# A change to a kernel

A Trainium2 kernel in raw Bass. Each change is traced through the code before it is run; then its result is given, and at the end why.

## The inputs

From the reference program:

~~~python
kernel_name = 'mk_conv_seq_d4_conv_nhwc256_ffa9a0'
~~~

The reference program's inputs, by name, type and shape:

~~~text
x: float32 [2, 64, 64, 256]
L0_conv_Wq: float32 [256, 256]
L0_conv_Wk: float32 [256, 256]
L0_conv_Wv1: float32 [256, 256]
L0_conv_Wv2: float32 [256, 256]
L0_conv_Wo: float32 [256, 256]
L0_conv_ln_agg_g: float32 [256]
L0_conv_ln_agg_b: float32 [256]
L0_conv_W1: float32 [256, 512]
L0_conv_b1: float32 [512]
L0_conv_W2: float32 [512, 256]
L0_conv_b2: float32 [256]
L0_conv_ln_out_g: float32 [256]
L0_conv_ln_out_b: float32 [256]
L1_conv_ln_gamma: float32 [256]
L1_conv_ln_beta: float32 [256]
L1_conv_w_q: float32 [256, 256]
L1_conv_b_q: float32 [256]
L1_conv_w_k: float32 [256, 256]
L1_conv_b_k: float32 [256]
L1_conv_w_v: float32 [256, 256]
L1_conv_b_v: float32 [256]
L1_conv_w_p: float32 [256, 256]
L1_conv_b_p: float32 [256]
L2_conv_Wq: float32 [256, 256]
L2_conv_Wk: float32 [256, 256]
L2_conv_Wv1: float32 [256, 256]
L2_conv_Wv2: float32 [256, 256]
L2_conv_Wo: float32 [256, 256]
L2_conv_ln_agg_g: float32 [256]
L2_conv_ln_agg_b: float32 [256]
L2_conv_W1: float32 [256, 512]
L2_conv_b1: float32 [512]
L2_conv_W2: float32 [512, 256]
L2_conv_b2: float32 [256]
L2_conv_ln_out_g: float32 [256]
L2_conv_ln_out_b: float32 [256]
L3_conv_kernel: float32 [3, 3, 256]
~~~

## The kernel

This version passes the check below. Parts that the changes do not touch are left out, as marked.

~~~python
from contextlib import ExitStack
import numpy as np
import concourse.bass as bass
from concourse import mybir
F32 = mybir.dt.float32
F32R = mybir.dt.float32r
ALU = mybir.AluOpType
ACT = mybir.ActivationFunctionType
AX_X = mybir.AxisListType.X
AX_XY = mybir.AxisListType.XY
P = 128
B, N, E, H = 2, 64, 256, 8
D = E // H
# ... lines 14 to 16 left out
R = P // D
# ... lines 18 to 26 left out
TOK = N * N
# ... lines 28 to 30 left out
    def __init__(self, half, odd, per=2):
        self.half, self.odd, self.per = half, odd, per
# ... lines 33 to 45 left out
CREDIT = 96
def after(step, per=1, nth=None):
    return step.number * per + (per if nth is None else nth) + CREDIT
def slot_after(step, dmas=1):
    return (step.pair + 1) * (16 * dmas) + CREDIT
def credit(nc, sems):
    with nc.Block() as block:
        @block.gpsimd
        def _(pool):
            for sem in sems:
                pool.sem_inc(sem, CREDIT)
# ... lines 57 to 59 left out
        def _(pool):
            for sem in sems:
                pool.sem_clear(sem)
def settle(eng, sem):
    eng.sem_inc(sem, 1)
def inverse_root(eng, lib, variance, root, to, tmp, sem, step):
    lib.reciprocal(to, root).then_inc(sem, 1)
    eng.wait_ge(sem, after(step, 5, 1))
    lib.tensor_tensor(tmp, to, to, ALU.mult).then_inc(sem, 1)
    eng.wait_ge(sem, after(step, 5, 2))
    lib.tensor_tensor(tmp, tmp, variance, ALU.mult).then_inc(sem, 1)
    eng.wait_ge(sem, after(step, 5, 3))
    lib.tensor_scalar(tmp, tmp, -0.5, 1.5, ALU.mult, ALU.add).then_inc(sem, 1)
    eng.wait_ge(sem, after(step, 5, 4))
    lib.tensor_tensor(to, to, tmp, ALU.mult).then_inc(sem, 1)
    eng.wait_ge(sem, after(step, 5))
def high_part(lib, to, of):
    return lib.tensor_copy(to, of)
def triangle_layer(nc, consts, x, w, out, name):
    with ExitStack() as ctx:
# ... lines 80 to 83 left out
        psum = ctx.enter_context(nc.psum_tensor(f"{name}_psum", [P, 8, BANK], F32))
# ... lines 85 to 91 left out
        scores = sb("scores", [P, R * N, N])
        scores_i = scores[:, :, :].rearrange("p (r i) l -> p r i l", r=R)
        neg_max = sb("neg_max", [P, R * N])[:, :]
        neg_max_i = neg_max.rearrange("p (r i) -> p r i", r=R)
        work = sb("work", [P, 15744])
        at = [0]
        def part(n):
            at[0] += n
            assert at[0] <= 15744
            return work[:, at[0] - n:at[0]]
        x_row = [part(2 * E).rearrange("p (t c) -> p t c", t=2) for _ in range(2)]
        x_col = [part(2 * E).rearrange("p (t c) -> p t c", t=2) for _ in range(2)]
# ... lines 104 to 112 stand in the diff
        v1_diag = part(E * 32)
        prod_d = [part(CU * N) for _ in range(2)]
        prod_p = [part(CU * N) for _ in range(2)]
        a_sb = [part(HPOOL * N) for _ in range(2)]
        probs = part(2 * R * N)
        x_pair, x_res, x_pairT, hn, hT, on = (part(E) for _ in range(6))
        o_sb = part(REGIONS * P).rearrange("p (k i j) -> p k i j", k=REGIONS, i=2)
        reluT = part(F)
        small = sb("small", [P, 80])
        sums = [small[:, 16 + 8 * k:24 + 8 * k] for k in range(2)]
# ... lines 123 to 131 left out
        with nc.Block() as block:
            @block.sync
            def _(sp):
                for dst, src in ((wv1, w["Wv1"]), (w1, w["W1"]), (w2, w["W2"])):
                    sp.dma_start(dst[:, :, :], src.rearrange("(k p) n -> p k n", p=P)).then_inc(weights_in, 16)
                wo_rows = w["Wo"].rearrange("(k q g) n -> g q k n", k=REGIONS, g=4)
                for g in range(4):
                    for i in range(2):
                        rows = slice(32 * g + 16 * i, 32 * g + 16 * i + 16)
                        sp.dma_start(wo[rows, :, :], wo_rows[g]).then_inc(weights_in, 16)
                for dst, src in ((agg_g, w["ln_agg_g"]), (agg_b, w["ln_agg_b"]), (b1, w["b1"]), (b2, w["b2"])):
                    sp.dma_start(dst[:, :], src.rearrange("(k p) -> p k", p=P), allow_slow_non_contiguous=True).then_inc(weights_in, 16)
                for dst, src in ((out_g, w["ln_out_g"]), (out_b, w["ln_out_b"])):
                    sp.dma_start(dst[:, :], src.rearrange("(a n) -> a n", a=1).to_broadcast([P, E])).then_inc(weights_in, 16)
            @block.tensor
            def _(pe):
                pe.wait_ge(weights_in, 16 * WEIGHTS)
                for f in range(FC):
                    for k in range(KC):
                        mm = nc.tensor.matmul(psum[:, 0, f:f + 1], w1[:, k, f * P:f * P + P], b2[:, k:k + 1],
                                              start=(k == 0), stop=(k == KC - 1))
                mm.then_inc(b1_mm, 1)
            @block.vector
            def _(dve):
                for i in range(2):
                    ins = nc.vector.tensor_reduce(row_mask[:, i:i + 1],
                                                  eye.rearrange("p (g i q) -> p i g q", g=4, i=2)[:, i], AX_XY, ALU.add)
                ins.then_inc(mask_made, 1)
                dve.wait_ge(b1_mm, 1)
                nc.vector.tensor_tensor(b1[:, :], b1[:, :], psum[:, 0, 0:FC], ALU.subtract).then_inc(b1_made, 1)
                nc.vector.tensor_tensor(agg_b[:, :], agg_b[:, :], b2[:, :], ALU.add).then_inc(b_made, 1)
# ... lines 163 to 170 stand in the diff
                 "probs_ready", "a_mm", "a_copy", "d_ready", "p_ready", "unit_mm",
                 "o_copy", "wo_mm", "h0_ready", "stats1", "mean1", "stats2",
                 "mean2", "root", "rstd", "hn_ready", "hT_mm", "hT_copy", "w1_mm",
                 "relu_ready", "w2_mm", "on_ready", "scaled", "out_ready", "out_stored",
                 "settled", "sp_settled")
        s = {k: sem(k) for k in names}
        credit(nc, s.values())
        rows_in, cols_in = (s["rows_in0"], s["rows_in1"]), (s["cols_in0"], s["cols_in1"])
        with nc.Fori(0, B) as b:
            def group_steps(eng, body):
                half = b * (GROUPS // 2)
                body(Step(half, -1), None)
                for g in range(2):
                    body(Step(half, g), (0, g))
                with eng.Fori(0, GROUPS // 2 - 2) as i:
                    for u in range(2):
                        body(Step(half + i, 2 + u), (i, 2 + u))
                for g in (GROUPS - 2, GROUPS - 1):
                    body(Step(half, g), (0, g))
            with nc.Block() as block:
                t_bank, qk_bank = (0, 1), (2, 3)
                v2_psum = psum[:, 4, :].rearrange("p (a n) -> p a n", a=2)
                s_psum = psum[:, 6:8, :].rearrange("p a n -> p (a n)")
                @block.sync
                def _(sp):
                    def load(g, i):
                        sp.wait_ge(s["xT_mm"], after(g - 2))
                        for t in range(2):
                            sp.dma_start(x_row[g.slot][:, t, :],
                                         x_toks[bass.ds(b, 1), bass.ds(i * 2 + t, 1)].rearrange("a s p c -> p (a s c)")
                                         ).then_inc(rows_in[g.slot], 16)
                            for j in range(2):
                                sp.dma_start(x_col[g.slot][N * j:N * j + N, t, :],
                                             x_cols[bass.ds(b, 1), bass.ds(i * 2 + t, 1), j].rearrange("a s r c -> r (a s c)")
                                             ).then_inc(cols_in[g.slot], 16)
                    half = b * (GROUPS // 2)
                    load(Step(half, 0), 0)
                    for dst, src in ((wq, w["Wq"]), (wk, w["Wk"]), (wv2, w["Wv2"])):
                        sp.dma_start(dst, src.rearrange("(k p) n -> p k n", p=P)).then_inc(s["qkv_in"], 16)
                    load(Step(half, 1), 1)
                    with sp.Fori(0, GROUPS // 2 - 1) as i:
                        for u in range(2):
# ... lines 213 to 221 stand in the diff
                        nxt = g + 1
                        if where is None or g.odd < GROUPS - 1:
                            pe.wait_ge(rows_in[nxt.slot], slot_after(nxt, 2))
                            pe.wait_ge(cols_in[nxt.slot], slot_after(nxt, 4))
                            pe.wait_ge(s["rowT_copy"], after(nxt - 1))
                            pe.wait_ge(s["colT_copy"], after(nxt - 1))
                            for bank, src in ((t_bank[0], x_row[nxt.slot]), (t_bank[1], x_col[nxt.slot])):
                                for k in range(KC):
                                    for t in range(2):
                                        c = (k * 2 + t) * P
                                        mm = nc.tensor.transpose(psum[:, bank, c:c + P], src[:, t, k * P:k * P + P], eye)
                            mm.then_inc(s["xT_mm"], 1)
                        if where is not None:
                            pe.wait_ge(s["v2_copy"], after(g - 1))
                            for a in range(2):
                                for k in range(KC):
                                    mm = nc.tensor.matmul(v2_psum[:, a, :], colT[g.slot][:, k, a * P:(a + 1) * P],
                                                          wv2[:, k, :], start=(k == 0), stop=(k == KC - 1))
                            mm.then_inc(s["v2_mm"], 1)
                        if where is None or g.odd < GROUPS - 1:
                            if where is None:
                                pe.wait_ge(s["qkv_in"], (b + 1) * 48 + CREDIT)
# ... lines 244 to 251 stand in the diff
                                    for k in range(KC):
                                        mm = nc.tensor.matmul(psum[:, bank, t * 2 * P:(t + 1) * 2 * P],
                                                              wt[:, k, t * P:t * P + P], src[:, k],
                                                              start=(k == 0), stop=(k == KC - 1))
# ... lines 256 to 270 stand in the diff
                def _(act):
                    def body(g, where):
                        nxt = g + 1
                        if where is None or g.odd < GROUPS - 1:
                            act.wait_ge(s["xT_mm"], after(nxt))
                            act.wait_ge(s["qk_mm"], after(nxt - 1))
                            nc.scalar.activation(rowT[:, :, :], psum[:, t_bank[0], :].rearrange("p (k n) -> p k n", k=KC),
                                                 ACT.Copy).then_inc(s["rowT_copy"], 1)
                        if where is not None:
                            i, u = where
                            act.wait_ge(s["v2_mm"], after(g))
                            for odd in range(2):
                                of = v2_psum[N * odd:N * odd + N, :, :]
                                for twice in range(2):
                                    rows = slice(N * twice, N * twice + N)
                                    to = v2[rows, :, bass.ds((i * 2 + u) * 4, 4)].rearrange("p n (a b) -> p b n a", b=2)[:, odd]
                                    ins = nc.scalar.activation(to, of.rearrange("p a n -> p n a"), ACT.Copy)
                            ins.then_inc(s["v2_copy"], 1)
                        if where is None or g.odd < GROUPS - 1:
                            act.wait_ge(s["qk_mm"], after(nxt))
                            act.wait_ge(s["scores_mm"], after(nxt - 2))
# ... lines 292 to 312 stand in the diff
                    def body(g, where):
                        nxt = g + 1
                        if where is None or g.odd < GROUPS - 1:
                            dve.wait_ge(s["xT_mm"], after(nxt))
                            dve.wait_ge(s["v2_mm"], after(nxt - 2))
                            nc.vector.tensor_copy(colT[nxt.slot], psum[:, t_bank[1], :].rearrange("p (k n) -> p k n", k=KC)
                                                  ).then_inc(s["colT_copy"], 1)
                        if where is not None and where[1] > 0:
# ... lines 321 to 335 stand in the diff
                        nc.vector.tensor_reduce(group_max, scores[:, :, bass.ds((i * 2 + u) * 4, 4)], AX_X, ALU.max
                                                ).then_inc(s["group_max"], 1)
                        dve.wait_ge(s["group_max"], after(g))
                        nc.vector.tensor_tensor(neg_max, neg_max, group_max, ALU.max).then_inc(s["maxima"], 1)
                    def after_maxima(g):
                        return g.number + 2 * b + 2 + CREDIT
                    nc.vector.memset(neg_max, float(np.finfo(np.float32).min)).then_inc(s["maxima"], 1)
                    group_steps(dve, body)
# ... lines 344 to 346 left out
                    nc.vector.tensor_scalar(neg_max, neg_max, -1.0 / float(np.sqrt(D)), None, ALU.mult
# ... lines 348 to 351 left out
            ND, NPL = len(ORDINAL["D"]), len(ORDINAL["P"])
            LOW = P
            LAST_LOW = ORDINAL["D"][LOW // CU - 1]
            A, OW, T, V, Y, X, Z = (0, 1), 2, 3, 4, 5, 6, 7
# ... lines 356 to 360 left out
            def first_channel(u):
                e = UNITS[u]
                return (0 if e == "D" else HD * D) + ORDINAL[e].index(u) * CU
            def pair_steps(eng, body):
# ... lines 365 to 370 left out
                with eng.Fori(0, HALF - 2) as i:
# ... lines 372 to 375 left out
            def single_steps(eng, body):
# ... lines 377 to 382 left out
                with eng.Fori(2, PAIRS - 2) as n:
# ... lines 384 to 386 left out
            def after_root(n, nth=5, per=5):
                return (n.number + b - 1) * per + nth + CREDIT
# ... lines 389 to 395 left out
            with nc.Block() as block:
                @block.sync
                def _(sp):
                    def load_pair(m, i):
                        sp.wait_ge(s["pairT_mm"], after(m - 1))
                        sp.dma_start(x_pair, x_toks[bass.ds(b, 1), bass.ds(i, 1)].rearrange("a s p c -> p (a s c)")
                                     ).then_inc(s["pair_in"], 16)
                    def load_res(m, i):
                        sp.wait_ge(s["h0_ready"], after(m - 1))
                        sp.dma_start(x_res, x_toks[bass.ds(b, 1), bass.ds(i, 1)].rearrange("a s p c -> p (a s c)")
                                     ).then_inc(s["res_in"], 16)
                    def store(m, i):
                        sp.wait_ge(s["out_ready"], after(m))
                        sp.dma_start(out_toks[bass.ds(b, 1), bass.ds(i, 1)].rearrange("a s p c -> p (a s c)"),
# ... lines 410 to 428 left out
                def _(pe):
                    def unit(n, u):
                        if UNITS[u] == "D":
                            k = ORDINAL["D"].index(u)
# ... lines 433 to 451 left out
                    def body(n, prep, units, dense, last, i):
# ... lines 453 to 488 left out
                        if prep:
                            pe.wait_ge(s["probs_ready"], after(nxt))
                            a_bank = psum[:, T, :].rearrange("p (t r j) -> p t r j", t=2, r=R)
                            for r in range(R):
# ... lines 493 to 520 left out
                def _(act):
                    def body(n, prep, units, dense, last, i):
                        nxt, prv, old = n + 1, n - 1, n - 2
                        if last:
                            act.wait_ge(s["w1_mm"], after(old))
                            act.wait_ge(s["w2_mm"], after(old - 1))
                            for f in range(FC):
                                ins = nc.scalar.activation(reluT[:, f * P:f * P + P], psum[:, Z, f * P:f * P + P],
                                                           ACT.Relu, bias=b1[:, f:f + 1])
                            ins.then_inc(s["relu_ready"], 1)
                        if prep:
                            act.wait_ge(s["a_copy"], after(nxt - 1))
                            for c in range(2 * R):
                                r, ii = divmod(c, 2)
                                ins = nc.scalar.activation(
                                    psum[:, T, c * N:c * N + N],
                                    scores_i[:, r, bass.ds((i + 1) * 2 + ii, 1), :].rearrange("p a l -> p (a l)"),
                                    ACT.Exp, bias=neg_max_i[:, r, bass.ds((i + 1) * 2 + ii, 1)], scale=1.0 / float(np.sqrt(D)),
                                    accum_out=sums[nxt.slot][:, c:c + 1])
                            ins.then_inc(s["exp_ready"], 1)
# ... lines 541 to 546 left out
                        if prep:
                            act.wait_ge(s["pairT_mm"], after(nxt))
                            act.wait_ge(s["v1_mm"], after(nxt - 1))
                            nc.scalar.activation(x_pairT, psum[:, V, 0:E], ACT.Copy).then_inc(s["pairT_copy"], 1)
# ... lines 551 to 555 left out
                        if prep:
# ... lines 557 to 559 left out
                            nc.scalar.activation(a_sb[nxt.slot], psum[:, T, HD * N:H * N], ACT.Copy)
                            nc.scalar.activation(psum[:, A[nxt.slot], 0:HD * N], psum[:, T, 0:HD * N], ACT.Copy
# ... lines 562 to 567 left out
                        if dense:
                            act.wait_ge(s["hT_mm"], after(prv))
                            act.wait_ge(s["w2_mm"], after(prv - 1))
                            for k in range(KC):
                                ins = nc.scalar.activation(hT[:, k * P:k * P + P], psum[:, Y, k * P:k * P + P], ACT.Identity,
                                                           bias=agg_b[:, k:k + 1], scale=agg_g[:, k:k + 1])
                            ins.then_inc(s["hT_copy"], 1)
                        if prep:
                            act.wait_ge(s["v1_mm"], after(nxt))
                            act.wait_ge(s["v1_diag_zero"], b + 1 + CREDIT)
                            act.wait_ge(s["unit_mm"], after(nxt - 1, NU, LAST_LOW + 1))
                            put_v1(0).then_inc(s["v1_low"], 1)
                        if units:
                            act.wait_ge(s["unit_mm"], after(n, NU))
                            act.wait_ge(s["wo_mm"], after(n - 1))
                            for ii in range(2):
                                ins = nc.scalar.activation(o_sb[:, :, ii, :],
                                                           psum[:, OW, 0:E].rearrange("p (k j) -> p k j", k=REGIONS),
                                                           ACT.Copy, scale=row_mask[:, ii:ii + 1])
                            ins.then_inc(s["o_copy"], 1)
# ... lines 588 to 590 left out
                    def put_v1(upper):
                        for ii in range(2):
                            rows = slice(N * ii, N * ii + N)
                            first = v1_diag[rows, LOW * 32 * upper + 16 * ii:]
                            to = bass.AP(first.tensor, first.offset,
                                         [list(first.ap[0]), [64 * 32, 2], [4 * 32 + 1, 16], [32, 4]])
                            ins = nc.scalar.activation(to, psum[rows, V, E + LOW * upper:E + LOW * upper + LOW].rearrange(
                                "p (k q g) -> p k q g", k=2, g=4), ACT.Copy)
                        return ins
                    pair_steps(act, body)
                @block.vector
                def _(dve):
                    def unit(n, k):
# ... lines 604 to 606 left out
                        dve.wait_ge(s["unit_mm"], product_free(n, k, "D"))
                        nc.vector.tensor_tensor(prod_d[k % 2].rearrange("p (d j) -> p d j", d=CU), v2[:, c:c + CU, :],
                                                psum[:, A[n.slot], (c // D) * N:(c // D + 1) * N].unsqueeze(1).to_broadcast([P, CU, N]),
                                                ALU.mult).then_inc(s["d_ready"], 1)
                    def body(n, prep, units, dense, last, i):
                        nxt, prv, old = n + 1, n - 1, n - 2
                        if isinstance(i, int) and i == -1:
                            nc.vector.memset(psum[:, X, E:E + 8], 1.0).then_inc(s["small_set"], 1)
                            nc.vector.memset(eps, EPS_TRI).then_inc(s["small_set"], 1)
                            dve.wait_ge(s["small_set"], b * 2 + 2 + CREDIT)
# ... lines 617 to 627 left out
                        if prep:
# ... lines 629 to 632 left out
                            nc.vector.tensor_tensor(probs.rearrange("p (c l) -> p c l", c=2 * R),
                                                    psum[:, T, :].rearrange("p (c l) -> p c l", c=2 * R),
                                                    inv.unsqueeze(2).to_broadcast([P, 2 * R, N]), ALU.mult
# ... lines 636 to 671 left out
                def _(pool):
                    def unit(n, k):
                        c = HD * D + k * CU
                        h = c // D - HD
# ... lines 676 to 696 left out
def global_layer(nc, consts, x, w, xn_dram, q_dram, out):
# ... lines 698 to 701 left out
    with ExitStack() as ctx:
# ... lines 703 to 706 left out
        psum = ctx.enter_context(nc.psum_tensor("global_psum", [P, 8, BANK], F32))
# ... lines 708 to 717 left out
        at = [0]
        def part(n):
            at[0] += n
            return work[:, at[0] - n:at[0]]
        x_in = [part(T4 * E).rearrange("p (t c) -> p t c", t=T4) for _ in range(2)]
        centred = part(T4 * E).rearrange("p (t c) -> p t c", t=T4)
        xn = [part(T4 * E).rearrange("p (t c) -> p t c", t=T4) for _ in range(2)]
        xnT = part(KC * BANK).rearrange("p (k n) -> p k n", k=KC)
        qT_out = [part(KC * BANK).rearrange("p (k n) -> p k n", k=KC) for _ in range(2)]
        k_sum = part(KC * BANK).rearrange("p (k n) -> p k n", k=KC)
        v_sum = part(T4 * E).rearrange("p (t c) -> p t c", t=T4)
        stats, mv = part(T4 * 6), part(T4 * 2)
        rstd, root, tmp, variance = (part(T4) for _ in range(4))
        at[0] = 0
        rows = [part(TOK) for _ in range(2)]
        qT = [part(KC * P).rearrange("p (k n) -> p k n", k=KC) for _ in range(2)]
        xn_in = [part(E) for _ in range(2)]
        xn_bp = [part(E) for _ in range(2)]
        y = [part(E) for _ in range(2)]
        maxima, row_max = part(CHUNK), part(1)
        neg_max = [part(1) for _ in range(2)]
        EXPS = 4
        sums, total = [part(EXPS) for _ in range(2)], part(1)
        inv = [part(1) for _ in range(2)]
# ... lines 742 to 750 left out
            def _(sp):
                n = 0
                for dst, src in ((wq, w["w_q"]), (wk, w["w_k"]), (wv, w["w_v"]), (wp, w["w_p"])):
                    sp.dma_start(dst[:, :, :], src.rearrange("(k p) n -> p k n", p=P)).then_inc(weights_in, 16)
                    n += 1
                for dst, src in ((bq, w["b_q"]), (bk, w["b_k"]), (bv, w["b_v"])):
                    sp.dma_start(dst[:, :], src.rearrange("(k p) -> p k", p=P), allow_slow_non_contiguous=True).then_inc(weights_in, 16)
                    n += 1
                for dst, src in ((gamma, w["ln_gamma"]), (beta, w["ln_beta"]), (bp, w["b_p"])):
                    sp.dma_start(dst[:, :], src.rearrange("(a n) -> a n", a=1).to_broadcast([P, E])).then_inc(weights_in, 16)
                    n += 1
                sp.wait_ge(weights_in, 16 * n)
            WEIGHTS = 10
            @block.tensor
            def _(pe):
                pe.wait_ge(weights_in, 16 * WEIGHTS)
                for k in range(KC):
                    for m in range(KC):
                        mm = nc.tensor.transpose(psum[:, 0, (m * KC + k) * P:(m * KC + k + 1) * P], wv[:, k, m * P:m * P + P], eye)
                mm.then_inc(wvT_mm, 1)
                pe.wait_ge(wvT_copy, 1)
                for k in range(KC):
                    for m in range(KC):
                        nc.tensor.matmul(psum[:, 1, k * E:(k + 1) * E], wvT[:, m, k * P:k * P + P], wp[:, m, :],
                                         start=(m == 0), stop=(m == KC - 1))
                pe.wait_ge(bv_wide, 1)
                for m in range(KC):
                    mm = nc.tensor.matmul(psum[:, 2, 0:E], bv_rows[:, m, 0:P], wp[:, m, :],
                                          start=(m == 0), stop=(m == KC - 1))
                mm.then_inc(fold_mm, 1)
            @block.vector
            def _(dve):
                dve.wait_ge(weights_in, 16 * WEIGHTS)
                nc.vector.tensor_copy(bv_rows[:, :, 0:P], bv[:, :].unsqueeze(2).to_broadcast([P, KC, P])).then_inc(bv_wide, 1)
                dve.wait_ge(wvT_mm, 1)
                nc.vector.tensor_copy(wvT[:, :, 0:E], psum[:, 0, :].rearrange("p (m c) -> p m c", m=KC)).then_inc(wvT_copy, 1)
                dve.wait_ge(fold_mm, 1)
                nc.vector.tensor_copy(wv[:, :, :], psum[:, 1, :].rearrange("p (k n) -> p k n", k=KC)).then_inc(fold_copy, 1)
                nc.vector.tensor_tensor(bp[:, :], bp[:, :], psum[:, 2, 0:E], ALU.add).then_inc(bp_total, 1)
                dve.wait_ge(fold_copy, 1)
                dve.wait_ge(bp_total, 1)
        names = ("x_in0", "x_in1", "xn_out0", "xn_out1", "q_out0", "q_out1", "stats", "mean", "variance", "root", "rstd",
                 "centred", "scaled", "xn_ready", "xT_mm", "xT_copy", "qk_mm", "v_mm", "q_copy", "k_sum", "k_high", "k_low", "v_sum", "v_high", "v_low",
                 "qT_in0", "qT_in1", "res_in0", "res_in1", "res_ready", "scores_mm", "scores_copy",
# ... lines 795 to 801 left out
        with nc.Fori(0, B) as b:
            def group_steps(eng, body):
                half = b * (G // 2)
                body(Step(half, -1), None, True, False)
                with eng.Fori(0, G // 2 - 1) as i:
# ... lines 807 to 810 left out
            with nc.Block() as block:
                @block.sync
                def _(sp):
                    def load(g, i):
                        sp.wait_ge(s["centred"], after(g - 2, T4))
                        sp.dma_start(x_in[g.slot], toks[bass.ds(b, 1), bass.ds(i, 1)].rearrange("a g (t p) c -> p (a g t) c", p=P)
                                     ).then_inc(x_loaded[g.slot], 16)
                    def store(g, i):
                        sp.wait_ge(s["xn_ready"], after(g))
                        sp.dma_start(xn_toks[bass.ds(b, 1), bass.ds(i, 1)].rearrange("a g (t p) c -> p (a g t) c", p=P),
                                     xn[g.slot]).then_inc(xn_stored[g.slot], 16)
                        sp.wait_ge(s["q_copy"], after(g, KC))
                        for k in range(KC):
                            sp.dma_start(q_dram[bass.ds(b, 1), k, :, bass.ds(i * BANK, BANK)].rearrange("a p n -> p (a n)"),
# ... lines 825 to 840 left out
                def _(dve):
                    def norm(g):
                        dve.wait_ge(x_loaded[g.slot], slot_after(g))
                        dve.wait_ge(s["centred"], after(g - 1, T4))
                        for t in range(T4):
                            ins = nc.vector.bn_stats(stats[:, 6 * t:6 * t + 6], x_in[g.slot][:, t, :])
                        ins.then_inc(s["stats"], 1)
                        dve.wait_ge(s["stats"], after(g))
                        settle(dve, s["settled"])
                        for t in range(T4):
                            ins = nc.vector.bn_aggr(mv[:, 2 * t:2 * t + 2], stats[:, 6 * t:6 * t + 6])
                        ins.then_inc(s["mean"], 1)
# ... lines 853 to 861 left out
                    def body(g, i, ahead, now):
                        if ahead:
                            norm(g + 1)
                        if now:
                            keys, tiles = bass.ds(i * BANK, BANK), bass.ds(i * T4, T4)
# ... lines 867 to 876 left out
                def _(pool):
                    def body(g, i, low):
                        pool.wait_ge(s["centred"], after(g, T4))
                        pool.wait_ge(xn_stored[(g - 2).slot], slot_after(g - 2))
                        pool.wait_ge(s["xT_mm"], after(g - 1))
# ... lines 882 to 888 left out
                    def split(g, i):
                        pool.wait_ge(s["k_high"], after(g))
                        keys, tiles = bass.ds(i * BANK, BANK), bass.ds(i * T4, T4)
# ... lines 892 to 904 left out
                def _(pe):
                    def body(g, i, ahead, now):
                        if now:
                            pe.wait_ge(s["xT_copy"], after(g, KC))
                            pe.wait_ge(s["q_copy"], after(g - 1, KC))
# ... lines 910 to 915 left out
                            mm.then_inc(s["qk_mm"], 1)
# ... lines 917 to 924 left out
                        if ahead:
# ... lines 926 to 930 left out
                            mm.then_inc(s["xT_mm"], 1)
                    group_steps(pe, body)
                @block.scalar
                def _(act):
                    def body(g, i, ahead, now):
                        if now:
                            act.wait_ge(s["xT_mm"], after(g))
                            act.wait_ge(s["v_mm"], after(g - 1))
                            for k in range(KC):
                                nc.scalar.activation(xnT[:, k, :], psum[:, k, :], ACT.Copy).then_inc(s["xT_copy"], 1)
                        if ahead:
                            act.wait_ge(s["variance"], after(g + 1))
                            nc.scalar.activation(root, variance, ACT.Sqrt).then_inc(s["root"], 1)
                        if now:
                            act.wait_ge(s["qk_mm"], after(g))
                            act.wait_ge(q_stored[(g - 2).slot], slot_after(g - 2, KC))
                            for k in range(KC):
                                nc.scalar.activation(qT_out[g.slot][:, k, :], psum[:, 2 + k, :], ACT.Identity,
                                                     bias=bq[:, k:k + 1]).then_inc(s["q_copy"], 1)
                            act.wait_ge(s["k_low"], after(g - 1))
                            for k in range(KC):
                                nc.scalar.activation(k_sum[:, k, :], psum[:, 4 + k, :], ACT.Identity,
                                                     bias=bk[:, k:k + 1]).then_inc(s["k_sum"], 1)
                    group_steps(act, body)
# ... lines 955 to 957 left out
            def tile_steps(eng, body):
# ... lines 959 to 961 left out
                with eng.Fori(0, HALF - 2) as i:
# ... lines 963 to 968 left out
            with nc.Block() as block:
                @block.sync
                def _(sp):
                    def load(m, i):
                        sp.wait_ge(s["q_low"], after(m - 2))
                        sp.dma_start(qT[m.slot], q_dram[bass.ds(b, 1), :, :, bass.ds(i * P, P)].rearrange("a k p n -> p (a k) n")
                                     ).then_inc(qT_loaded[m.slot], 16)
                    def load_res(m, i):
                        sp.wait_ge(s["res_ready"], after(m - 2))
                        sp.dma_start(xn_in[m.slot], xn_tiles[bass.ds(b, 1), bass.ds(i, 1)].rearrange("a s p c -> p (a s c)")
                                     ).then_inc(res_loaded[m.slot], 16)
                    def store(m, i):
                        sp.wait_ge(s["y_ready"], after(m))
                        sp.dma_start(out_tiles[bass.ds(b, 1), bass.ds(i, 1)].rearrange("a s p c -> p (a s c)"),
# ... lines 983 to 1003 left out
                def _(pe):
                    def body(n, scores, probs, dense, i):
                        nxt, prv = n + 1, n - 1
                        def run(what, c):
                            if what == "S" and scores:
                                if c == 0:
                                    pe.wait_ge(s["q_low"], after(nxt))
                                if c >= 2:
                                    pe.wait_ge(s["scores_copy"], after(nxt, CHUNK, c - 1))
                                else:
                                    pe.wait_ge(s["scores_copy"], after(nxt - 1, CHUNK, CHUNK + c - 1))
                                keys = slice(c * BANK, (c + 1) * BANK)
# ... lines 1016 to 1019 left out
                                mm.then_inc(s["scores_mm"], 1)
                            if what == "T" and probs:
# ... lines 1022 to 1026 left out
                                for t in range(T4):
                                    mm = nc.tensor.transpose(psum[:, TB[c % 2], t * P:t * P + P],
                                                             rows[n.slot][:, c * BANK + t * P:c * BANK + (t + 1) * P], eye)
# ... lines 1030 to 1045 left out
                def _(act):
                    def body(n, scores, probs, dense, i):
                        nxt, prv = n + 1, n - 1
                        for c in range(CHUNK):
                            if scores:
                                act.wait_ge(s["scores_mm"], after(nxt, CHUNK, c + 1))
                                if c == 0:
                                    act.wait_ge(s["pT_mm"], after(nxt - 2, CHUNK))
                                nc.scalar.activation(rows[nxt.slot][:, c * BANK:(c + 1) * BANK], psum[:, SB[c % 2], :],
                                                     ACT.Copy).then_inc(s["scores_copy"], 1)
                        if scores:
                            act.wait_ge(s["neg_max"], after(nxt))
                            for e in range(EXPS):
                                part_ = rows[nxt.slot][:, e * (TOK // EXPS):(e + 1) * (TOK // EXPS)]
                                nc.scalar.activation(part_, part_, ACT.Exp, bias=neg_max[nxt.slot], scale=scale,
                                                     accum_out=sums[nxt.slot][:, e:e + 1]).then_inc(s["exp_ready"], 1)
                    tile_steps(act, body)
                @block.vector
                def _(dve):
                    def split_q(m):
                        dve.wait_ge(qT_loaded[m.slot], slot_after(m))
                        dve.wait_ge(s["scores_mm"], after(m - 2, CHUNK))
                        high_part(nc.vector, q_high[:, m.slot], qT[m.slot]).then_inc(s["q_high"], 1)
                        dve.wait_ge(s["q_high"], after(m))
                        nc.vector.tensor_tensor(q_low[:, m.slot], qT[m.slot], q_high[:, m.slot].bitcast(F32), ALU.subtract
                                                ).then_inc(s["q_low"], 1)
                    def body(n, scores, probs, dense, i):
# ... lines 1073 to 1084 left out
                        for at_, op in enumerate(ORDER):
                            what, c = op[0], int(op[1:])
                            if what == "S" and scores:
                                dve.wait_ge(s["scores_copy"], after(nxt, CHUNK, c + 1))
                                nc.vector.tensor_reduce(maxima[:, c:c + 1], rows[nxt.slot][:, c * BANK:(c + 1) * BANK],
# ... lines 1090 to 1115 left out
                def _(pool):
                    with pool.Fori(0, HALF) as i:
                        for u in range(2):
                            m = Step(b * HALF + i, u)
                            pool.wait_ge(res_loaded[m.slot], slot_after(m))
                            pool.wait_ge(s["y_ready"], after(m - 1 - u))
                            nc.gpsimd.tensor_tensor(xn_bp[m.slot], xn_in[m.slot], bp[:, :], ALU.add
                                                    ).then_inc(s["res_ready"], 1)
        clear(nc, [weights_in, wvT_mm, wvT_copy, bv_wide, fold_mm, fold_copy, bp_total, *s.values()])
def conv_layer(nc, consts, x, taps, out):
    G = N // 8
    NP = N + 2
    with ExitStack() as ctx:
# ... lines 1129 to 1132 left out
        psum = ctx.enter_context(nc.psum_tensor("conv_psum", [P, 8, BANK], F32))
# ... lines 1134 to 1141 left out
        names = ("taps_in", "cleared", "x_in0", "x_in1", "xT_mm", "image_copy", "summed", "products", "back_mm", "back_copy", "out0", "out1", "sp_settled")
# ... lines 1143 to 1147 left out
        with nc.Block() as block:
            @block.sync
            def _(sp):
                for k in range(KC):
                    sp.dma_start(tap[:, k, :], taps.rearrange("a b (k p) -> k p (a b)", p=P)[k], allow_slow_non_contiguous=True).then_inc(s["taps_in"], 16)
                sp.wait_ge(s["taps_in"], 16 * KC + CREDIT)
            @block.gpsimd
            def _(pool):
                nc.gpsimd.memset(image[:, 0, :], 0.0).then_inc(s["cleared"], 1)
            @block.vector
            def _(dve):
                nc.vector.memset(image[:, 1, :], 0.0).then_inc(s["cleared"], 1)
                dve.wait_ge(s["cleared"], 2 + CREDIT)
# ... lines 1161 to 1164 left out
        with nc.Fori(0, B) as b:
            half = b * (G // 2)
            def steps(eng, body):
                for g in range(-2, 2):
                    body(Step(half, g), g, True, g >= 0)
                with eng.Fori(0, G // 2 - 2) as i:
# ... lines 1171 to 1174 left out
            with nc.Block() as block:
                @block.sync
                def _(sp):
                    def load(g, i):
                        sp.wait_ge(s["xT_mm"], after(g - 2))
                        sp.dma_start(x_in[g.slot][:, :, :], toks[bass.ds(b, 1), bass.ds(i, 1)].rearrange("a g (t p) c -> p (a g t) c", p=P)
                                     ).then_inc(x_loaded[g.slot], 16)
                    def store(g, i):
                        sp.wait_ge(s["back_copy"], after(g))
                        sp.dma_start(out_toks[bass.ds(b, 1), bass.ds(i, 1)].rearrange("a g (t p) c -> p (a g t) c", p=P),
                                     tile[g.slot][:, :, :]).then_inc(stored[g.slot], 16)
                    for g in range(4):
                        load(Step(half, g), g)
                    with sp.Fori(0, G // 2 - 2) as i:
                        for u in range(2):
                            load(Step(half + i, 4 + u), i * 2 + 4 + u)
                            store(Step(half + i, u), i * 2 + u)
                    for g in range(G - 4, G):
                        store(Step(half, g), g)
                    for g in (G - 2, G - 1):
                        sp.wait_ge(stored[g % 2], slot_after(Step(half, g)))
                    settle(sp, s["sp_settled"])
                @block.tensor
                def _(pe):
                    def body(g, i, ahead, now):
                        nxt = g + 2
                        if ahead:
# ... lines 1202 to 1207 left out
                            mm.then_inc(s["xT_mm"], 1)
# ... lines 1209 to 1223 left out
                def _(act):
                    def body(g, i, ahead, now):
                        if now:
                            act.wait_ge(s["image_copy"], rows_in(g, i))
                            act.wait_ge(s["back_mm"], after(g - 2))
                            for q, (dy, dx) in enumerate(PROD):
                                for k in range(KC):
                                    nc.scalar.activation(prod[g.slot][:, q, k, :].rearrange("p (r c) -> p r c", c=N),
                                                         img[:, k, bass.ds(i * 8 + dy, 8), dx:dx + N], ACT.Copy,
                                                         scale=tap[:, k, dy * 3 + dx:dy * 3 + dx + 1]).then_inc(s["products"], 1)
                        if ahead:
                            nxt = g + 2
                            act.wait_ge(s["xT_mm"], after(nxt))
                            for k in range(KC):
                                nc.scalar.activation(img[:, k, bass.ds((i + 2) * 8 + 1, 8), 1:N + 1],
# ... lines 1239 to 1251 left out
                def _(dve):
                    def body(g, i, ahead, now):
                        if now:
                            dve.wait_ge(s["image_copy"], rows_in(g, i))
                            dve.wait_ge(s["back_mm"], after(g - 2))
                            for a, (dy, dx) in enumerate(SUMS):
                                for k in range(KC):
                                    to = acc[g.slot][:, k, :].rearrange("p (r c) -> p r c", c=N)
                                    plus = img[:, k, bass.ds(i * 8 + 1, 8), 1:N + 1] if a == 0 else to
                                    if a:
                                        dve.wait_ge(s["summed"], after(g, NS, (a - 1) * KC + k + 1))
                                    nc.vector.scalar_tensor_tensor(
                                        out=to, in0=img[:, k, bass.ds(i * 8 + dy, 8), dx:dx + N],
                                        scalar=tap[:, k, dy * 3 + dx:dy * 3 + dx + 1], in1=plus,
                                        op0=ALU.mult, op1=ALU.add).then_inc(s["summed"], 1)
                    steps(dve, body)
def conv_seq_kernel(nc, x, l0, l1, l2, taps, ident, pick, out):
    x1, x2, x3, xn = (nc.dram_tensor(k, (B, N, N, E), F32).ap() for k in ("x1", "x2", "x3", "xn"))
    q_dram = nc.dram_tensor("qT", (B, KC, P, TOK), F32).ap()
# ... lines 1271 to 1276 left out
            def _(sp):
                sp.dma_start(consts["eye"][:, :], ident[:, P:2 * P]).then_inc(consts_in, 16)
                sp.wait_ge(consts_in, 16)
# ... lines 1280 to 1301 left out
~~~

## The check

Each version is built for the chip and then run in the instruction-level simulator with its race detector on. The run must end, and the outputs must be finite and agree with the reference within bounds. A version can fail by a data race, a semaphore race, a deadlock, NaN or inf, wrong values, a read of memory that it has not written, or a refusal by the build. The simulator fills memory that was never written with NaN and refuses most reads of bytes that still belong to an earlier tile.

## Change 1, to the kernel above

~~~diff
--- before.py
+++ after.py
@@ -104,9 +104,7 @@
         rowT = part(KC * 2 * P).rearrange("p (k n) -> p k n", k=KC)
         colT = [part(KC * 4 * N).rearrange("p (k n) -> p k n", k=KC) for _ in range(2)]
         kT = [part(2 * 2 * P).rearrange("p (t n) -> p t n", t=2) for _ in range(2)]
-        q_diag_all = part(2 * 2 * 4 * R * N)
-        q_diag = [q_diag_all[:, k * 8 * R * N:(k + 1) * 8 * R * N].rearrange("p (t l r i) -> p t l r i", t=2, l=4, r=R)
-                  for k in range(2)]
+        qT = [part(2 * 2 * P).rearrange("p (t n) -> p t n", t=2) for _ in range(2)]
         wq, wk, wv2 = (part(KC * E).rearrange("p (k n) -> p k n", k=KC) for _ in range(3))
         group_max = part(R * N)
         at[0] = 0
@@ -163,8 +161,8 @@
                 dve.wait_ge(b1_made, 1)
                 dve.wait_ge(b_made, 1)
                 dve.wait_ge(mask_made, 1)
-        names = ("qkv_in", "rows_in0", "rows_in1", "cols_in0", "cols_in1", "diag_zero", "xT_mm", "rowT_copy",
-                 "colT_copy", "v2_mm", "v2_copy", "qk_mm", "kT_copy", "q0_copy", "q1_copy",
+        names = ("qkv_in", "rows_in0", "rows_in1", "cols_in0", "cols_in1", "xT_mm", "rowT_copy",
+                 "colT_copy", "v2_mm", "v2_copy", "qk_mm", "kT_copy", "q_copy",
                  "scores_mm", "scores_copy", "group_max", "maxima",
                  "pair_in", "res_in", "v1_diag_zero", "small_set", "pairT_mm",
                  "pairT_copy", "v1_mm", "v1_low", "v1_high", "exp_ready", "inv_ready",
@@ -213,9 +211,6 @@
                             load(Step(half + i, 2 + u), i * 2 + 2 + u)
                     sp.wait_ge(weights_in, 16 * WEIGHTS)
                     settle(sp, s["sp_settled"])
-                @block.gpsimd
-                def _(pool):
-                    nc.gpsimd.memset(q_diag_all, 0.0).then_inc(s["diag_zero"], 1)
                 @block.tensor
                 def _(pe):
                     def body(g, where):
@@ -244,8 +239,7 @@
                             pe.wait_ge(s["rowT_copy"], after(nxt))
                             pe.wait_ge(s["colT_copy"], after(nxt))
                             pe.wait_ge(s["kT_copy"], after(nxt - 1))
-                            pe.wait_ge(s["q0_copy"], after(nxt - 1))
-                            pe.wait_ge(s["q1_copy"], after(nxt - 1))
+                            pe.wait_ge(s["q_copy"], after(nxt - 1))
                             for bank, wt, src in ((qk_bank[0], wq, colT[nxt.slot]),
                                                   (qk_bank[1], wk, rowT[:, :, :])):
                                 for t in range(2):
@@ -256,15 +250,16 @@
                             mm.then_inc(s["qk_mm"], 1)
                         if where is not None:
                             pe.wait_ge(s["kT_copy"], after(g))
-                            pe.wait_ge(s["q0_copy"], after(g))
-                            pe.wait_ge(s["q1_copy"], after(g))
+                            pe.wait_ge(s["q_copy"], after(g))
                             pe.wait_ge(s["scores_copy"], after(g - 1))
                             for l in range(4):
-                                for t in range(2):
-                                    mm = nc.tensor.matmul(s_psum[N * t:N * t + N, l * R * N:(l + 1) * R * N],
-                                                          kT[g.slot][:, t, l * N:l * N + N],
-                                                          q_diag[g.slot][:, t, l].rearrange("p r i -> p (r i)"),
-                                                          start=True, stop=True)
+                                for r in range(R):
+                                    for t in range(2):
+                                        rows, c = slice(D * r, D * r + D), (l * R + r) * N
+                                        mm = nc.tensor.matmul(s_psum[N * t:N * t + N, c:c + N],
+                                                              kT[g.slot][rows, t, l * N:l * N + N],
+                                                              qT[g.slot][rows, t, l * N:l * N + N],
+                                                              start=True, stop=True, tile_position=(D * r, N * t))
                             mm.then_inc(s["scores_mm"], 1)
                     group_steps(pe, body)
                 @block.scalar
@@ -292,21 +287,11 @@
                             nc.scalar.activation(kT[nxt.slot][:, :, :],
                                                  psum[:, qk_bank[1], :].rearrange("p (t n) -> p t n", t=2),
                                                  ACT.Copy).then_inc(s["kT_copy"], 1)
-                            if where is None:
-                                act.wait_ge(s["diag_zero"], b + 1 + CREDIT)
-                            for r in range(2):
-                                ins = q_copy(nc.scalar, nxt, r)
-                            ins.then_inc(s["q0_copy"], 1)
                         if where is not None:
                             act.wait_ge(s["scores_mm"], after(g))
                             nc.scalar.activation(scores[:, :, bass.ds((i * 2 + u) * 4, 4)],
                                                  s_psum.rearrange("p (l n) -> p n l", l=4), ACT.Copy
                                                  ).then_inc(s["scores_copy"], 1)
-                    def q_copy(eng, g, r):
-                        rows = slice(D * r, D * r + D)
-                        return eng.activation(q_diag[g.slot][rows, :, :, r, :],
-                                              psum[rows, qk_bank[0], :].rearrange("p (t l i) -> p t l i", t=2, l=4),
-                                              ACT.Copy)
                     group_steps(act, body)
                 @block.vector
                 def _(dve):
@@ -321,15 +306,9 @@
                             max_over_l(g - 1, where[0], where[1] - 1)
                         if where is None or g.odd < GROUPS - 1:
                             dve.wait_ge(s["qk_mm"], after(nxt))
-                            dve.wait_ge(s["kT_copy"], after(nxt))
-                            if where is None:
-                                dve.wait_ge(s["diag_zero"], b + 1 + CREDIT)
-                            dve.wait_ge(s["q0_copy"], after(nxt))
-                            for r in range(2, R):
-                                rows = slice(D * r, D * r + D)
-                                ins = nc.vector.tensor_copy(q_diag[nxt.slot][rows, :, :, r, :],
-                                                            psum[rows, qk_bank[0], :].rearrange("p (t l i) -> p t l i", t=2, l=4))
-                            ins.then_inc(s["q1_copy"], 1)
+                            dve.wait_ge(s["scores_mm"], after(nxt - 2))
+                            nc.vector.tensor_copy(qT[nxt.slot], psum[:, qk_bank[0], :].rearrange("p (t n) -> p t n", t=2)
+                                                  ).then_inc(s["q_copy"], 1)
                     def max_over_l(g, i, u):
                         dve.wait_ge(s["scores_copy"], after(g))
                         dve.wait_ge(s["maxima"], after_maxima(g - 1))
~~~

### Trace

1. The hunks, in order.
 - Hunk 1: `q_diag_all` (2·2·4·4·64 = 4096 words per partition) and its two slots go. `qT`, two slots of 512 words, comes in. The first-phase part of `work` shrinks by 3072 words.
 - Hunk 2: semaphores `diag_zero`, `q0_copy` and `q1_copy` go, and `q_copy` comes in.
 - Hunk 3: the Pool memset of `q_diag_all` goes.
 - Hunk 4: before the q/k matmuls into banks 2 and 3, PE waits on `q_copy` instead of the two old semaphores.
 - Hunk 5: the scores matmuls into banks 6 and 7 change from 8 (all 128 rows, 256 columns) to 32 (32 rows, 64 columns), with `tile_position=(D * r, N * t)`.
 - Hunk 6: ACT loses its q copies and the `diag_zero` wait.
 - Hunk 7: DVE copies all of bank 2 into `qT`, waiting on `qk_mm` and `scores_mm`. Its waits on `kT_copy`, `diag_zero` and `q0_copy` go.

2. Shapes of `qT`. D = 256/8 = 32, R = 4, N = 64, P = 128. `part(2 * 2 * P)` is 512 words, viewed as [128, 2, 256]. The source `psum[:, qk_bank[0], :]` is 512 fp32 words with the same view. The old view `p (t l i)` has strides 256, 64 and 1, so `qT[..][rows, t, l*N:l*N+N]` names the same q values. The shapes close. `part` is sequential, so `wq`, `wk`, `wv2` and `group_max` only move down, still under 15744.

3. Are the new products the same numbers? The old operand held q of row group r in column block r and zeros elsewhere, so block r summed only rows 32r..32r+31. The new matmul takes `kT[g.slot][rows, ...]` and `qT[g.slot][rows, ...]` with the same rows. Its column is (l·4+r)·64, and the old one was l·256 + r·64. For l=3, r=3 it is 960..1023, the end of bank 7. The values close if the writes land intact.

4. Bank limits and written-bits. For l=0 and 1 the columns 0..511 are bank 6; for l=2 and 3 they are bank 7. No 64-column output crosses 512. Each matmul is a whole group with `start=True, stop=True`, so a later clear of the bank's bits loses no data. No later matmul accumulates onto these columns. This closes.

5. Is `qT` ordered for its writer and reader? PE waits `s["q_copy"], after(g)` before the scores. DVE waits `s["scores_mm"], after(nxt - 2)` before reusing the slot.
 - First trip at b=0: g=-1, nxt=0, nxt-2=-2, so the wait is -2+1+96 = 95, already met by the credit.
 - Middle trip g=5: nxt=6 in slot 0, and the wait is for group 4, the slot's earlier reader.
 - Last preparation, g=GROUPS-2: nxt=GROUPS-1 waits for GROUPS-3.
 The parity is right, and each count grows by one per group.

6. Is bank 2 safe? The DVE read waits `qk_mm` at `after(nxt)`. The next write of bank 2 waits `q_copy` and `kT_copy` at `after(nxt - 1)`. The removed DVE waits on `kT_copy` and `q0_copy` stood before its read of bank 2, which ACT read too. ACT now reads only `qk_bank[1]`, which is bank 3. Simultaneous reads are in different banks, so the removed waits leave no conflict there.

7. Could the new DVE wait make a cycle? In body g, DVE needs scores of g-1. PE issues those in its own body g-1, after `kT_copy` and `q_copy` of g-1 and `scores_copy` of g-2. DVE made `q_copy` of g-1 in its body g-2. No edge leads forward, so there is no deadlock. Apart from the credit, all `q_copy` increments are from DVE and all `scores_mm` increments from PE, so their counts have one source each.

8. Do leftovers remain? No printed line still names `diag_zero`, `q0_copy`, `q1_copy` or `q_diag`. `v1_diag_zero` is a separate name and stays. `s.values()` feeds the credit, so `q_copy` receives 96.

9. Operand legality in hunk 5. Both inputs start at partition 32r, one of 0, 32, 64 and 96. The output starts at 64t. `tile_position` equals (32r, 64t), as the Trainium skill's TensorE page requires: row from the inputs' start, column from the output's. K=32 and M=64 fit from those starts. How the builder chooses a tile size from this is not printed. Nothing printed makes it illegal.

10. What orders the 32 matmuls among themselves? For l=0 the sequence is:
 - r=0, t=0: tile (0,0), bank 6, partitions 0..63, columns 0..63
 - r=0, t=1: tile (0,64), bank 6, partitions 64..127
 - r=1, t=0: tile (32,0), bank 6, partitions 0..63, columns 64..127
 - r=1, t=1: tile (32,64), bank 6, partitions 64..127
 The first two are different column tiles on different quadrants, which may share a bank. The first and third are different row tiles writing the same bank and the same quadrants 0 and 1. Does queue order suffice? The Trainium skill's PSUM page says different row tiles may not access one bank at the same time and that software must synchronise them. It reports `PSUM_COLLISION` at 4 or more fp32 columns per matmul; these have 64. The TensorE page has matmuls in different row groups running concurrently, with starts about 4 ns apart. In-order completion does not stop their writes from overlapping.

11. Does any line separate them? The only increment in the nest is `mm.then_inc(s["scores_mm"], 1)` after all three loops, and PE has no wait between r=0 and r=1. The weights of (32,0) load into other rows of the array, so they need not wait for (0,0). The pattern repeats at r=1→2 and 2→3, and l=0→1 goes from row tile 96 back to row tile 0, still in bank 6. Bank 7 sees it for l=2 and 3. It is present from group 0. The replaced version used all 128 rows in each matmul, so it had one row tile and no such pair.

12. Remaining place: ACT reads `s_psum` after `scores_mm` of g, and PE writes it again after `scores_copy` of g-1. Banks 6 and 7 are ordered across engines.

13. Weighing. Step 2 to step 8 and step 12 close: layout, slots, counts and removed waits all agree. Step 10 and step 11 stay open: row tiles 0, 32, 64 and 96 write the same bank and quadrants with nothing between them, in every group. That is a PSUM bank conflict between unordered PE writes, and it is met at the first scores group. The doubt left is whether the checker models row-tile concurrency, or whether the builder objects to the tile first. The forecast is a race on PSUM.

Verdict before the run: it fails with a data race (chance of passing: 27 in 100).

### Result

The version failed with a data race.

~~~text
PsumBankConflict: PSUM bank conflict (core 0): PE WRITE(tri0_psum) and the earlier PE WRITE(tri0_psum) both use PSUM bank 6, partitions 0-31, and nothing orders them: the earlier instruction is PE instruction #45 and engine PE is only synchronized with PE instructions through #32. PSUM collision: two Tensor Engine matmuls from different row tiles (stationary operands at SBUF partitions 0 and 32, tiling mode 32x64) write the same PSUM bank quadrant (partitions 0-63 and 0-63) without ordering. The PE array runs different row tiles of one tiling mode concurrently; on trn2 this is NRT error 1004 (PSUM_COLLISION) at 4 or more fp32 columns per matmul and silently wrong sums at 1-2 columns.
Prior Instruction I-474 :  PE Matmult wait:S[tri0_scores_copy]>=R[PE_tmp_407] out=[dt.float32@tri0_psum_set+3072:[[4096, 64], [1, 64]]] in=[dt.float32@tri0_work_set+4608:[[15744, 32], [1, 64]], dt.float32@tri0_work_set+3584:[[15744, 32], [1, 64]]] start_tensor_calc=True stop_tensor_calc=True tile_size=(32, 64) tile_position=(0, 0) 
Current Instruction I-476 :  PE Matmult out=[dt.float32@tri0_psum_set+3136:[[4096, 64], [1, 64]]] in=[dt.float32@tri0_work_set+508416:[[15744, 32], [1, 64]], dt.float32@tri0_work_set+507392:[[15744, 32], [1, 64]]] start_tensor_calc=True stop_tensor_calc=True tile_size=(32, 64) tile_position=(32, 0) 
~~~

## Trying a fix

Step 10 and step 11 found it: I-474 at `tile_position=(0, 0)` and I-476 at `(32, 0)` both write bank 6 of `tri0_psum`, partitions 0-63, 64 columns apart, with PE synchronised only through #32. A repair must make each row tile wait for its predecessor's completion. Putting `r` outermost leaves three such hand-overs per group.

~~~diff
--- before.py
+++ after.py
@@ -163,5 +163,5 @@
                 dve.wait_ge(mask_made, 1)
         names = ("qkv_in", "rows_in0", "rows_in1", "cols_in0", "cols_in1", "xT_mm", "rowT_copy",
-                 "colT_copy", "v2_mm", "v2_copy", "qk_mm", "kT_copy", "q_copy",
+                 "colT_copy", "v2_mm", "v2_copy", "qk_mm", "kT_copy", "q_copy", "row_tile",
                  "scores_mm", "scores_copy", "group_max", "maxima",
                  "pair_in", "res_in", "v1_diag_zero", "small_set", "pairT_mm",
@@ -253,6 +253,6 @@
                             pe.wait_ge(s["q_copy"], after(g))
                             pe.wait_ge(s["scores_copy"], after(g - 1))
-                            for l in range(4):
-                                for r in range(R):
+                            for r in range(R):
+                                for l in range(4):
                                     for t in range(2):
                                         rows, c = slice(D * r, D * r + D), (l * R + r) * N
@@ -261,4 +261,7 @@
                                                               qT[g.slot][rows, t, l * N:l * N + N],
                                                               start=True, stop=True, tile_position=(D * r, N * t))
+                                if r < R - 1:
+                                    mm.then_inc(s["row_tile"], 1)
+                                    pe.wait_ge(s["row_tile"], after(g, R - 1, r + 1))
                             mm.then_inc(s["scores_mm"], 1)
                     group_steps(pe, body)
~~~

Row tiles 0, 32, 64 and 96 now run one after another, each behind the last matmul of the one before. The step from row tile 96 to the next group's 0 is covered by the existing `scores_copy` wait. `row_tile` gains three per group, matching `after(g, R - 1, r + 1)` with the credit of 96, and every increment is waited for by PE. The remaining risk is a fault elsewhere in change 1 that the conflict hid. Chance of passing: 88 in 100.

The patched version passed the check.

The run confirms that ordering the row tiles closes the conflict and that the `row_tile` counts agree; the patched version was not run on a chip. The patch cures the fault and keeps `qT` and the 32-row matmuls. It gives up all overlap between row tiles of a group, also where one would write bank 6 while its predecessor writes bank 7, which is slightly more order than needed. So it was too strict to say that a repair must make each row tile wait for its predecessor's completion: a wait or an explicit drain is needed only between row tiles that write the same bank and quadrant, and keeping them in different banks or quadrants would also do. The loop swap was not tested alone.

## Why change 1 failed

The deciding rule is on the Trainium skill's PSUM page: different row tiles of one tiling mode may not write one bank and quadrant at the same time, software has to order them, and queue order is not enough. Before the change each scores matmul used all 128 rows, so there was only one row tile.

A chip would be harmed too: at 64 fp32 columns the skill reports error 1004. This kernel on a chip is not run.

The trace in hindsight. Steps 10 and 11 decided it, and they hold. The runs settle the two doubts of step 13: the builder accepted the tile as `tile_size=(32, 64)`, and the checker does model row tiles running concurrently. The patched version passed with only the order inside the scores nest changed and one semaphore added, so the layout, slots and removed waits of steps 2 to 8 hid no second fault that this check finds. Steps 5 and 7, and the `row_tile` counts of the patch, lean on `Step` arithmetic whose lines are partly left out.

To carry over. When full-row matmuls are split into row tiles by `tile_position`, list bank and quadrants for each row tile: two row tiles of one tiling mode that share a bank and a quadrant need a wait or an explicit drain between them, or different banks or quadrants, since PE queue order does not separate their writes.
